# A change to a kernel

A Trainium2 kernel in raw Bass. Each change is traced through the code before it is run; then its result is given, and at the end why.

## The kernel

This version passes the check below. Lines that stand in the diff are not repeated here, as marked.

~~~python
import concourse.bass as bass
from concourse import mybir
from contextlib import ExitStack
def cin_tower_kernel(nc, dense_ctx, ids, tables, w_top1, b_top1, w_top2, b_top2, w_top3,
                     w_cin0, w_cin1, w_cin2, y_out):
    fp32, bf16, i32 = mybir.dt.float32, mybir.dt.bfloat16, mybir.dt.int32
    ALU, ACT = mybir.AluOpType, mybir.ActivationFunctionType
    P = 128
    BATCH, FIELDS = ids.shape
    EMB = tables[0].shape[1]
    HID = w_cin1.shape[2]
    CTX = dense_ctx.shape[1]
    TOP1, TOP2 = w_top1.shape[1], w_top2.shape[1]
    BT = P
    TILES = BATCH // BT
    PAR = 2
    HALF = 512
    N = 2 * HALF
    DQ = HALF // BT
    ND = N // BT
    PARTS = 3
    SK = PARTS * FIELDS
    ROWS = FIELDS * HID // P
    ROTS = 5
# ... lines 25 to 52 stand in the diff
        eng.wait_ge(sem, value)
    with ExitStack() as ctx:
        def sb(name, shape, dt=fp32):
            return ctx.enter_context(nc.sbuf_tensor(name, shape, dt))
# ... lines 57 to 63 stand in the diff
        t1b = sb("t1b", [HID + CTX, TOP1])
        t2 = sb("t2", [P, TOP1 // P, TOP2])
        t3 = sb("t3", [P, TOP2 // P])
        b1 = sb("b1", [P, TOP1 // P])
        b2 = sb("b2", [P, TOP2 // P])
        ident = sb("ident", [P, P])
# ... lines 70 to 104 stand in the diff
        s_top = sem("s_top")
        s_idx = sem("s_idx")
        s_dense = sem("s_dense")
        s_ident0 = sem("s_ident0")
        s_ident = sem("s_ident")
        s_const = sem("s_const")
        s_sel = sem("s_sel")
        s_w0sum = sem("s_w0sum")
        s_gather = sem("s_gather")
        s_split = sem("s_split")
        s_add = [sem(f"s_add{n}") for n in range(1, 4)]
        s_parts = sem("s_parts")
# ... lines 117 to 122 stand in the diff
        s_x3 = sem("s_x3")
        s_sum1 = sem("s_sum1")
        s_sum2 = sem("s_sum2")
        s_sum3 = sem("s_sum3")
        s_tower = sem("s_tower")
        s_act = sem("s_act")
        s_y = sem("s_y")
        block = ctx.enter_context(nc.Block())
        @block.sync
        def _(sp):
            def load_tile(i):
                if not (isinstance(i, int) and i == 0):
# ... lines 135 to 148 stand in the diff
            load_dense(0)
            sp.dma_start(w1[:, :, :], w_cin1.rearrange("m h k -> (m h) k").rearrange("(t p) k -> p t k", p=P)).then_inc(s_w12, 16)
            sp.dma_start(w2[:, :, :], w_cin2.rearrange("m h k -> (m h) k").rearrange("(t p) k -> p t k", p=P)).then_inc(s_w12, 16)
            sp.wait_ge(s_wide, 64)
            for q in range(RQ):
                at = slice(q * FIELDS, (q + 1) * FIELDS)
                sp.dma_start(w0[at, :, :], bass.AP(w0_wide.tensor, q * HID, [
                    [(2 * FIELDS + 1) * HID, FIELDS], [RQ * HID, ROTS], [1, HID]])).then_inc(s_w0, 16)
                sp.dma_start(w0_mirror[at, :, :], bass.AP(w0_tall.tensor, q * FIELDS * HID, [
                    [(FIELDS + 1) * HID, FIELDS], [RQ * FIELDS * HID, ROTS], [1, HID]])).then_inc(s_w0, 16)
            sp.dma_start(t1a[:, :], w_top1[0:P, :]).then_inc(s_top, 16)
            sp.dma_start(t1b[:, :], w_top1[P:, :]).then_inc(s_top, 16)
            sp.dma_start(t2[:, :, :], w_top2.rearrange("(t p) n -> p t n", p=P)).then_inc(s_top, 16)
            sp.dma_start(t3[:, :], w_top3.rearrange("(t p) o -> p (t o)", p=P),
                         allow_slow_non_contiguous=True).then_inc(s_top, 16)
            sp.dma_start(b1[:, :], b_top1.rearrange("(t p) -> p t", p=P),
                         allow_slow_non_contiguous=True).then_inc(s_top, 16)
# ... lines 166 to 177 stand in the diff
            nc.gpsimd.memset(zero[:, :], 0.0).then_inc(s_ident0, 1)
            zeros = zero[:, :].to_broadcast([P, FIELDS * EMB])
            nc.gpsimd.memset(ident[:, :], 0.0).then_inc(s_ident0, 1)
            pool.wait_ge(s_ident0, 2)
            nc.gpsimd.affine_select(out=ident[:, :], in_=ident[:, :], compare_op=ALU.not_equal, fill=1.0,
                                    base=0, pattern=[[-1, P]], channel_multiplier=1).then_inc(s_ident, 1)
            def gather(i):
                pool.drain()
                for f in range(FIELDS):
                    pool.indirect_dma_start(
                        out=emb[:, f * EMB:(f + 1) * EMB], out_offset=None, in_=tables[f],
# ... lines 189 to 194 stand in the diff
                pool.wait_ge(s_split, i * 3 + 2)
                nc.gpsimd.tensor_tensor(parts[:, 1, :], rest[:, :], zeros, ALU.add).then_inc(s_split, 1)
                pool.wait_ge(s_split, i * 3 + 3)
                nc.gpsimd.tensor_tensor(parts[:, 2, :], rest[:, :], parts[:, 1, :], ALU.subtract).then_inc(s_parts, 1)
            def sum_d(x, lo, layer, i, par, out, done):
# ... lines 200 to 206 stand in the diff
                pool.wait_ge(add, base + 2)
                a, b = t[r, HALF:HALF + BT], t[r, HALF + BT:HALF + q]
                if par == 0:
                    nc.gpsimd.tensor_tensor(half_sum[r, layer, :], a, b, ALU.add).then_inc(done, 1)
                else:
                    nc.gpsimd.tensor_tensor(t[r, 0:BT], a, b, ALU.add).then_inc(add, 1)
                    pool.wait_ge(add, base + 3)
                    nc.gpsimd.tensor_tensor(out, t[r, 0:BT], half_sum[r, layer, :], ALU.add).then_inc(done, 1)
            def sum1(i, par, *also):
                pool.drain()
# ... lines 217 to 223 stand in the diff
                    pool.wait_ge(sem_, value)
                pool.wait_ge(s_x2, i * PAR + par + 1)
                sum_d(x2, HID, 1, i, par, za[HID:P, :], s_sum2)
            def sum3(i, par, *also):
                pool.drain()
                for sem_, value in also:
# ... lines 230 to 259 stand in the diff
            dve.wait_ge(s_ident, 1)
            nc.vector.tensor_copy(ident_h[:, :], ident[:, :])
            nc.vector.tensor_tensor(fold[:, :], ident[0:SK, 0:FIELDS], ident[0:SK, FIELDS:2 * FIELDS],
                                    ALU.add).then_inc(s_const, 1)
            dve.wait_ge(s_const, 1)
            for c in range(2):
# ... lines 266 to 340 stand in the diff
                if stage == 1:
                    pe.wait_ge(s_sum1, (i + 1) * PAR)
                    pe.wait_ge(s_sum2, (i + 1) * PAR)
                    pe.wait_ge(s_sum3, (i + 1) * PAR)
                    for m in range(TOP1 // P):
                        cols = slice(m * P, (m + 1) * P)
                        nc.tensor.matmul(tower[:, cols], t1a[:, cols], za[:, :], start=True, stop=False)
                        mm = nc.tensor.matmul(tower[:, cols], t1b[:, cols], zb[:, :], start=False, stop=True)
                if stage == 2:
                    for m in range(TOP2 // P):
                        cols = slice(m * P, (m + 1) * P)
                        for k in range(TOP1 // P):
                            mm = nc.tensor.matmul(tower[:, cols], t2[:, k, cols], h1[:, k, :],
                                                  start=(k == 0), stop=(k == TOP1 // P - 1))
                if stage == 3:
                    for k in range(TOP2 // P):
                        mm = nc.tensor.matmul(tower[0:1, 0:BT], t3[:, k:k + 1], h2[:, k, :],
                                              start=(k == 0), stop=(k == TOP2 // P - 1))
# ... lines 359 to 403 stand in the diff
                period(i, 0)
                period(i, 1)
            period(TILES - 1, 0)
            period(TILES - 1, 1, last=True)
            for stage in range(4):
# ... lines 409 to 444 stand in the diff
                    act.wait_ge(s_sum3, p)
                for c in range(2):
                    done = nc.scalar.activation(x3[:, c * HALF:(c + 1) * HALF], acc2[c * HID:(c + 1) * HID, :], ACT.Relu)
                done.then_inc(s_x3, 1)
            def tower_step(i, stage):
                act.wait_ge(s_tower, i * 4 + stage + 1)
                if stage == 0:
                    done = nc.scalar.activation(zb[HID:HID + CTX, :], tower[0:CTX, 0:BT], ACT.Copy)
                if stage == 1:
                    for m in range(TOP1 // P):
                        done = nc.scalar.activation(h1[:, m, :], tower[:, m * P:(m + 1) * P], ACT.Relu, bias=b1[:, m:m + 1])
                if stage == 2:
                    for m in range(TOP2 // P):
                        done = nc.scalar.activation(h2[:, m, :], tower[:, m * P:(m + 1) * P], ACT.Relu, bias=b2[:, m:m + 1])
                if stage == 3:
                    done = nc.scalar.activation(yv[:, :], tower[0:1, 0:BT], ACT.Copy)
# ... lines 461 to 487 stand in the diff
            with act.Fori(1, TILES - 1) as i:
                period(i, 0)
                period(i, 1)
            period(TILES - 1, 0)
            period(TILES - 1, 1, last=True)
            relu3(TILES * PAR - 1, last=True)
            for stage in range(4):
                tower_step(TILES - 1, stage)
def kernel(**inputs):
    import numpy as np
    import concourse.bacc as bacc
    from concourse.bass_utils import run_bass_kernel_spmd
    nc = bacc.Bacc("TRN2", target_bir_lowering=False, num_devices=1)
    arrays, aps = {}, {}
    for name, value in inputs.items():
        a = np.ascontiguousarray(value)
        arrays[f"in_{name}"] = a
        aps[name] = nc.dram_tensor(f"in_{name}", a.shape, mybir.dt.from_np(a.dtype), kind="ExternalInput").ap()
    batch, fields = inputs["ids"].shape
    y = nc.dram_tensor("out_y", (batch, 1), mybir.dt.float32, kind="ExternalOutput").ap()
    cin_tower_kernel(nc, aps["dense_ctx"], aps["ids"], [aps[f"tbl_{f}"] for f in range(fields)],
                     aps["W_top1"], aps["b_top1"], aps["W_top2"], aps["b_top2"], aps["W_top3"],
                     aps["L0_rec_W0"], aps["L0_rec_W1"], aps["L0_rec_W2"], y)
    return run_bass_kernel_spmd(nc, [arrays], core_ids=[0]).results[0]["out_y"]
~~~

## The check

Each version is built for the chip and then run in the instruction-level simulator with its race detector on. The run must end, and the outputs must be finite and agree with the reference within bounds. A version can fail by a data race, a semaphore race, a deadlock, NaN or inf, wrong values, a read of memory that it has not written, or a refusal by the build. The simulator fills memory that was never written with NaN and refuses most reads of bytes that still belong to an earlier tile.

## Change 1, to the kernel above

~~~diff
--- before.py
+++ after.py
@@ -25,28 +25,51 @@
     RQ = P // FIELDS
     NROT = ROTS * RQ
     SYM = FIELDS - NROT
-    A0, B0, C0 = 0, ROWS, ROWS + ROTS
-    STEPS = 2 * ROWS + ROTS
+    DMA_ROWS = 12
+    GROUP = 4
+    GROUPS = DMA_ROWS // GROUP
+    AHEAD = 4
+    N0, C0 = ROWS - AHEAD, ROWS
+    STEPS = 2 * ROWS
     RING = 4
-    EARLY = 11
     JOBS = [[] for _ in range(STEPS)]
-    for k in range(ROWS - EARLY):
-        JOBS[A0 + k].append(("row", EARLY + k))
-    JOBS[A0 + 6].append(("stack", 0))
-    for k in range(1 + ROTS):
-        JOBS[A0 + 8 + k].append(("rot", k))
-    for t in range(EARLY):
-        JOBS[C0 + (3 * t) // 2].append(("row", t))
-    PER_PERIOD = ROWS + 1 + 1 + ROTS
-    FIRST_JOBS = [("stack", 0)] + [("rot", k) for k in range(1 + ROTS)] + [("row", t) for t in range(EARLY)]
-    TOWER_AT = {7: 0, 17: 1, 20: 2, 23: 3}
+    for t in range(DMA_ROWS, ROWS):
+        at = C0 + t + 2
+        JOBS[at % STEPS].append(("row", t, 1 if at < STEPS else 0))
+    JOBS[C0 + 1].append(("stack", 0, 2))
+    JOBS[C0 + 3].append(("field", 0, 2))
+    for k in range(ROTS):
+        JOBS[C0 + 4 + 2 * k].append(("rot", k, 2))
+    SUM0_AT = {s: s for s in range(ROTS)}
+    PROLOGUE = [("stack", 0, 0), ("field", 0, 0)] + [("rot", k, 0) for k in range(ROTS)]
+    LATER = [("row", t, 0) for t in range(DMA_ROWS, ROWS) if C0 + t + 2 < STEPS]
+    FIRST_JOBS = [list(x) for x in JOBS]
+    FIRST_JOBS[1].append(("stack", 0, 1))
+    FIRST_JOBS[2].append(("field", 0, 1))
+    for k in range(ROTS):
+        FIRST_JOBS[3 + k].append(("rot", k, 1))
+    FIRST_SUM0_AT = {5 + k: k for k in range(ROTS)}
+    TOWER_AT = {9: 0, 12: 1, 15: 2, 18: 3}
+    PERIODS = TILES * PAR
+    def jobs_of(p, s):
+        found = FIRST_JOBS[s] if p == 0 else JOBS[s]
+        return [(kind, k, up) for kind, k, up in found if p is None or p + up < PERIODS]
+    NUMBER = {}
+    for kind, k, p in PROLOGUE + LATER:
+        NUMBER[kind, k, p] = len(NUMBER)
+    for p in range(PERIODS):
+        for s in range(STEPS):
+            for kind, k, up in jobs_of(p, s):
+                NUMBER[kind, k, p + up] = len(NUMBER)
+    PER_PERIOD = sum(len(x) for x in JOBS)
+    def job_no(kind, k, p):
+        return NUMBER[kind, k, p] if isinstance(p, int) else NUMBER[kind, k, 4] + (p - 4) * PER_PERIOD
+    def job_buffer(kind, k, par, p):
+        return job_no(kind, k, p if isinstance(p, int) else 4 + par) % 2
     def step_no(p, s, last=False):
-        return p * STEPS + ROTS + s - (ROTS if last and s >= C0 else 0)
-    def job_no(p, j):
-        return p * PER_PERIOD + len(FIRST_JOBS) + j
-    STACK_JOB, ROT_JOB, ROW_JOB = ROWS - EARLY, ROWS - EARLY + 1, ROWS - EARLY + 2 + ROTS
-    def row_job(p, t):
-        return job_no(p - 1, ROW_JOB + t) if t < EARLY else job_no(p, t - EARLY)
+        return p * STEPS + AHEAD + s - (AHEAD if last and s >= C0 else 0)
+    def slot(par, t):
+        return par * DMA_ROWS + t if t < DMA_ROWS else DMA_ROWS + t
     def wait_for(eng, sem, value):
         if isinstance(value, int) and value <= 0:
             return
@@ -57,7 +80,6 @@
         def sem(name):
             return ctx.enter_context(nc.semaphore(name))
         w0 = sb("w0", [P, ROTS, HID])
-        w0_mirror = sb("w0_mirror", [P, ROTS, HID])
         w1 = sb("w1", [P, ROWS, HID])
         w2 = sb("w2", [P, ROWS, HID])
         t1a = sb("t1a", [P, TOP1])
@@ -70,35 +92,39 @@
         ident_h = sb("ident_h", [P, P], bf16)
         fold = sb("fold", [SK, FIELDS])
         unit = sb("unit", [SK, 2 * FIELDS], bf16)
-        sel_row = sb("sel_row", [SK, ROWS, P], bf16)
-        sel_rot = sb("sel_rot", [SK, 1 + ROTS, P], bf16)
+        sel_row = sb("sel_row", [SK, ROWS - DMA_ROWS, P], bf16)
+        sel_rot = sb("sel_rot", [SK, ROTS, P], bf16)
+        row_col = sb("row_col", [FIELDS, 2, HID])
         idx = sb("idx", [P, FIELDS], i32)
         emb = sb("emb", [P, FIELDS * EMB])
         zero = sb("zero", [P, 1])
-        rest = sb("rest", [P, FIELDS * EMB])
         parts = sb("parts", [P, PARTS, FIELDS * EMB], bf16)
         dense = sb("dense", [P, CTX])
-        stack = sb("stack", [SK, N], bf16)
-        rows = sb("rows", [P, ROWS, N])
-        rots = sb("rots", [P, 1 + ROTS, N])
-        prod = sb("prod", [P, RING + 1, N])
-        x1 = sb("x1", [P, N])
+        stack = [sb(f"stack{n}", [SK, N], bf16) for n in range(2)]
+        x3_field = sb("x3_field", [HID + FIELDS, N])
+        x3, field = x3_field[0:HID, :], x3_field[HID:HID + FIELDS, :]
+        rows = sb("rows", [P, DMA_ROWS + ROWS, N])
+        squares = sb("squares", [P, ROTS, N])
+        prod = sb("prod", [P, RING, N])
+        x1 = [sb(f"x1{n}", [P, N]) for n in "ab"]
         x2 = sb("x2", [P, N])
-        x3 = sb("x3", [HID, N])
-        tmp = [sb(f"tmp{n}", [P, HALF + HALF // 2]) for n in range(1, 4)]
+        tmp = sb("tmp", [P, HALF + HALF // 2])
+        rest = tmp[:, 0:FIELDS * EMB]
         half_sum = sb("half_sum", [P, 3, BT])
         za = sb("za", [P, BT])
         zb = sb("zb", [HID + CTX, BT])
         h1 = sb("h1", [P, TOP1 // P, BT])
+        w0_mirror = h1[:, :, :].rearrange("p m b -> p (m b)")[:, 0:ROTS * HID].rearrange("p (t k) -> p t k", k=HID)
         h2 = sb("h2", [P, TOP2 // P, BT])
         yv = sb("yv", [1, BT])
         spread = [ctx.enter_context(nc.psum_tensor(f"spread{i}", [P, N], fp32)) for i in range(2)]
         acc0 = ctx.enter_context(nc.psum_tensor("acc0", [P, HALF], fp32))
-        acc1 = ctx.enter_context(nc.psum_tensor("acc1", [P, HALF], fp32))
+        acc1 = [ctx.enter_context(nc.psum_tensor(f"acc1{n}", [P, HALF], fp32)) for n in "ab"]
         acc2 = ctx.enter_context(nc.psum_tensor("acc2", [P, HALF], fp32))
-        tower = ctx.enter_context(nc.psum_tensor("tower", [P, HALF], fp32))
+        tower = acc0
         w0_wide = nc.dram_tensor("w0_wide", [FIELDS, 2 * FIELDS, HID], fp32, kind="Internal").ap()
         w0_tall = nc.dram_tensor("w0_tall", [2 * FIELDS, FIELDS, HID], fp32, kind="Internal").ap()
+        field_dram = nc.dram_tensor("field_dram", [2, FIELDS, N], fp32, kind="Internal").ap()
         s_wide = sem("s_wide")
         s_w0 = sem("s_w0")
         s_w12 = sem("s_w12")
@@ -117,6 +143,10 @@
         s_spread = sem("s_spread")
         s_copied = sem("s_copied")
         s_prod = sem("s_prod")
+        s_field = sem("s_field")
+        s_rows = [sem(f"s_rows{g}") for g in range(GROUPS)]
+        s_sum0 = sem("s_sum0")
+        s_w0loads = sem("s_w0loads")
         s_used = sem("s_used")
         s_x1 = sem("s_x1")
         s_x2 = sem("s_x2")
@@ -135,14 +165,29 @@
                     sp.wait_ge(s_gather, i * FIELDS * 16)
                 sp.dma_start(idx[:, :], ids[bass.ts(i, BT), :]).then_inc(s_idx, 16)
             def load_dense(i):
-                if not (isinstance(i, int) and i == 0):
-                    sp.wait_ge(s_tower, (i - 1) * 4 + 1)
                 sp.dma_start(dense[:, :], dense_ctx[bass.ts(i, BT), :]).then_inc(s_dense, 16)
             def store(i):
                 sp.wait_ge(s_act, (i + 1) * 4)
                 sp.dma_start(y_out[bass.ts(i, BT), :].rearrange("b o -> o b"), yv[:, :]).then_inc(s_y, 16)
                 sp.wait_ge(s_y, (i + 1) * 16)
+            def field_out(p, par):
+                sp.wait_ge(s_copied, job_no("field", 0, p) + 1)
+                sp.dma_start(field_dram[par, :, :], field[:, :]).then_inc(s_field, 16)
+                sp.wait_ge(s_field, (p + 1) * 16)
+            def rows_in(p, par):
+                for g in range(GROUPS):
+                    if g > 0 and not (isinstance(p, int) and p < 2):
+                        sp.wait_ge(s_prod, step_no(p - 2, C0 + g * GROUP + GROUP - 1) + 1)
+                    first = slot(par, g * GROUP)
+                    for c in range(2):
+                        src = bass.AP(field_dram.tensor, (par * FIELDS + 2 * g * GROUP + c) * N,
+                                      [[0, HID], [2 * N, GROUP], [1, N]])
+                        sp.dma_start(rows[c * HID:(c + 1) * HID, first:first + GROUP, :], src).then_inc(s_rows[g], 16)
             load_tile(0)
+            sp.dma_start(prod[0:FIELDS, 0:2, :].rearrange("a x y -> a (x y)"),
+                         w_cin0.rearrange("a b k -> a (b k)")).then_inc(s_w0loads, 16)
+            sp.dma_start(prod[0:FIELDS, 2:4, :].rearrange("b x y -> b (x y)").rearrange("b (a k) -> b a k", k=HID),
+                         w_cin0.rearrange("a b k -> b a k")).then_inc(s_w0loads, 16)
             for c in range(2):
                 sp.dma_start(w0_wide[:, c * FIELDS:(c + 1) * FIELDS, :], w_cin0).then_inc(s_wide, 16)
                 sp.dma_start(w0_tall[c * FIELDS:(c + 1) * FIELDS, :, :], w_cin0).then_inc(s_wide, 16)
@@ -166,12 +211,28 @@
             sp.dma_start(b2[:, :], b_top2.rearrange("(t p) -> p t", p=P),
                          allow_slow_non_contiguous=True).then_inc(s_top, 16)
             load_tile(1)
-            with sp.Fori(1, TILES - 1) as i:
-                load_tile(i + 1)
-                store(i - 1)
-                load_dense(i)
-            store(TILES - 2)
-            load_dense(TILES - 1)
+            for p in range(2):
+                field_out(p, p)
+                rows_in(p, p)
+            def turn(i, ids_too=True, first=False, last=False):
+                if ids_too and not first:
+                    load_tile(i + 2)
+                if not last:
+                    field_out(i * PAR + 2, 0)
+                    rows_in(i * PAR + 2, 0)
+                if first:
+                    load_tile(2)
+                else:
+                    store(i - 1)
+                    load_dense(i)
+                if not last:
+                    field_out(i * PAR + 3, 1)
+                    rows_in(i * PAR + 3, 1)
+            turn(0, first=True)
+            with sp.Fori(1, TILES - 2) as i:
+                turn(i)
+            turn(TILES - 2, ids_too=False)
+            turn(TILES - 1, ids_too=False, last=True)
             store(TILES - 1)
         @block.gpsimd
         def _(pool):
@@ -189,6 +250,8 @@
                         in_offset=bass.IndirectOffsetOnAxis(ap=idx[:, f:f + 1], axis=0)).then_inc(s_gather, 16)
             def split(i):
                 pool.drain()
+                if not (isinstance(i, int) and i == 0):
+                    pool.wait_ge(s_spread, job_no("stack", 0, (i - 1) * PAR + 1) + 1)
                 nc.gpsimd.tensor_tensor(parts[:, 0, :], emb[:, :], zeros, ALU.add).then_inc(s_split, 1)
                 pool.wait_ge(s_split, i * 3 + 1)
                 nc.gpsimd.tensor_tensor(rest[:, :], emb[:, :], parts[:, 0, :], ALU.subtract).then_inc(s_split, 1)
@@ -200,7 +263,7 @@
                 r = slice(lo, lo + HID)
                 q = HALF // 2
                 add, base = s_add[layer], i * 5 + 2 * par
-                t = tmp[layer]
+                t = tmp
                 nc.gpsimd.tensor_tensor(t[r, 0:HALF], x[r, 0:HALF], x[r, HALF:N], ALU.add).then_inc(add, 1)
                 pool.wait_ge(add, base + 1)
                 nc.gpsimd.tensor_tensor(t[r, HALF:HALF + q], t[r, 0:q], t[r, q:HALF], ALU.add).then_inc(add, 1)
@@ -217,7 +280,7 @@
                 for sem_, value in also:
                     pool.wait_ge(sem_, value)
                 pool.wait_ge(s_x1, i * PAR + par + 1)
-                sum_d(x1, 0, 0, i, par, za[0:HID, :], s_sum1)
+                sum_d(x1[par], 0, 0, i, par, za[0:HID, :], s_sum1)
             def sum2(i, par, *also):
                 pool.drain()
                 for sem_, value in also:
@@ -230,30 +293,30 @@
                     pool.wait_ge(sem_, value)
                 pool.wait_ge(s_x3, i * PAR + par + 1)
                 sum_d(x3, 0, 2, i, par, zb[0:HID, :], s_sum3)
-            def turn(i, first=False, last=False):
+            def turn(i, more=True, first=False):
                 if not first:
                     sum3(i - 1, 1)
-                if last:
-                    sum1(i, 0)
+                sum1(i, 0)
+                sum2(i, 0)
+                sum3(i, 0)
+                if more:
+                    sum1(i, 1, (s_idx, (i + 3) * 16))
+                    gather(i + 2)
+                    sum2(i, 1, (s_gather, (i + 3) * FIELDS * 16))
+                    split(i + 2)
                 else:
-                    sum1(i, 0, (s_idx, (i + 2) * 16))
-                if not last:
-                    gather(i + 1)
-                    sum2(i, 0, (s_gather, (i + 2) * FIELDS * 16))
-                    split(i + 1)
-                else:
-                    sum2(i, 0)
-                sum3(i, 0)
-                sum1(i, 1)
-                sum2(i, 1)
-            pool.wait_ge(s_idx, 16)
-            gather(0)
-            pool.wait_ge(s_gather, FIELDS * 16)
-            split(0)
+                    sum1(i, 1)
+                    sum2(i, 1)
+            for i in range(2):
+                pool.wait_ge(s_idx, (i + 1) * 16)
+                gather(i)
+                pool.wait_ge(s_gather, (i + 1) * FIELDS * 16)
+                split(i)
             turn(0, first=True)
-            with pool.Fori(1, TILES - 1) as i:
+            with pool.Fori(1, TILES - 2) as i:
                 turn(i)
-            turn(TILES - 1, last=True)
+            turn(TILES - 2, more=False)
+            turn(TILES - 1, more=False)
             sum3(TILES - 1, 1)
         @block.vector
         def _(dve):
@@ -266,75 +329,98 @@
                 nc.vector.tensor_tensor(unit[:, c * FIELDS:(c + 1) * FIELDS], fold[:, :],
                                         ident[0:SK, 2 * FIELDS:3 * FIELDS], ALU.add).then_inc(s_const, 1)
             dve.wait_ge(s_const, 3)
-            nc.vector.tensor_copy(sel_rot[:, 0, :].rearrange("p (q m) -> p q m", q=RQ),
-                                  unit[:, 0:FIELDS].unsqueeze(1).to_broadcast([SK, RQ, FIELDS]))
             for j in range(NROT):
-                nc.vector.tensor_copy(sel_rot[:, 1 + j // RQ, (j % RQ) * FIELDS:(j % RQ + 1) * FIELDS],
-                                      unit[:, j:j + FIELDS])
+                nc.vector.tensor_tensor(sel_rot[:, j // RQ, (j % RQ) * FIELDS:(j % RQ + 1) * FIELDS],
+                                        unit[:, 0:FIELDS], unit[:, j:j + FIELDS], ALU.add)
             nc.vector.tensor_copy(sel_row[:, :, :].rearrange("p t (c h) -> p (t c) h", h=HID),
-                                  unit[:, 0:FIELDS].unsqueeze(2).to_broadcast([SK, FIELDS, HID])).then_inc(s_sel, 1)
+                                  unit[:, 2 * DMA_ROWS:FIELDS].unsqueeze(2)
+                                  .to_broadcast([SK, FIELDS - 2 * DMA_ROWS, HID])).then_inc(s_sel, 1)
             dve.wait_ge(s_w0, 2 * RQ * 16)
             for q in range(RQ):
                 at = slice(q * FIELDS, (q + 1) * FIELDS)
                 ts = [t for t in range(ROTS) if 1 <= t * RQ + q <= SYM]
                 span = slice(ts[0], ts[-1] + 1)
                 last = nc.vector.tensor_tensor(w0[at, span, :], w0[at, span, :], w0_mirror[at, span, :], ALU.add)
-            last.then_inc(s_w0sum, 1)
-            def pairs(p, k, n):
-                dve.wait_ge(s_copied, job_no(p - 1, ROT_JOB + 1 + k) + 1)
-                if k < RING:
-                    wait_for(dve, s_used, n - RING + 1)
-                nc.vector.tensor_tensor(prod[:, k, :], rots[:, 0, :], rots[:, 1 + k, :], ALU.mult).then_inc(s_prod, 1)
-            def outer(p, t, x, n, back=RING):
-                dve.wait_ge(s_copied, row_job(p, t) + 1)
-                wait_for(dve, s_used, n - back + 1)
-                nc.vector.tensor_tensor(prod[:, t % RING, :], rows[:, t, :], x[:, :], ALU.mult).then_inc(s_prod, 1)
-            def period(p, last=False):
-                dve.wait_ge(s_x1, p + 1)
+            last.then_inc(s_const, 1)
+            dve.wait_ge(s_w0loads, 32)
+            for c in range(2):
+                nc.vector.tensor_reduce(row_col[:, c, :], prod[0:FIELDS, 2 * c:2 * c + 2, :]
+                                        .rearrange("a x y -> a (x y)").rearrange("a (b k) -> a k b", k=HID),
+                                        mybir.AxisListType.X, ALU.add).then_inc(s_const, 1)
+            dve.wait_ge(s_const, 6)
+            nc.vector.tensor_scalar(w0[:, :, :], w0[:, :, :], 0.5, None, ALU.mult).then_inc(s_const, 1)
+            nc.vector.tensor_tensor(row_col[:, 0, :], row_col[:, 0, :], row_col[:, 1, :], ALU.add).then_inc(s_const, 1)
+            dve.wait_ge(s_const, 8)
+            nc.vector.scalar_tensor_tensor(out=w0[0:FIELDS, 0, :], in0=row_col[:, 0, :], scalar=-0.125,
+                                           in1=w0[0:FIELDS, 0, :], op0=ALU.mult, op1=ALU.add).then_inc(s_w0sum, 1)
+            def outer(p, par, layer, t, n):
+                if layer == 1 and t >= DMA_ROWS:
+                    dve.wait_ge(s_copied, job_no("row", t, p) + 1)
+                if layer == 1 and t < DMA_ROWS and t % GROUP == 0:
+                    dve.wait_ge(s_rows[t // GROUP], (p + 1) * 32)
+                if layer == 1 and t == 0:
+                    dve.wait_ge(s_x1, p + 1)
+                if layer == 2 and t == 0:
+                    dve.wait_ge(s_x2, p + 1)
+                wait_for(dve, s_used, n - RING + 1)
+                nc.vector.tensor_tensor(prod[:, t % RING, :], rows[:, slot(par, t), :],
+                                        x1[par][:, :] if layer == 1 else x2[:, :], ALU.mult).then_inc(s_prod, 1)
+            def period(i, par, last=False):
+                p = i * PAR + par
+                for t in range(AHEAD, ROWS):
+                    outer(p, par, 1, t, step_no(p, t - AHEAD))
+                if not last:
+                    for t in range(AHEAD):
+                        outer(p + 1, 1 - par, 1, t, step_no(p, N0 + t))
                 for t in range(ROWS):
-                    outer(p, t, x1, step_no(p, A0 + t))
-                if not last:
-                    for k in range(ROTS):
-                        pairs(p + 1, k, step_no(p, B0 + k))
-                dve.wait_ge(s_x2, p + 1)
-                for t in range(ROWS):
-                    outer(p, t, x2, step_no(p, C0 + t, last), RING + (t < RING and not last))
-            for k in range(ROTS):
-                pairs(0, k, k)
-            period(0)
-            period(1)
+                    outer(p, par, 2, t, step_no(p, C0 + t, last))
+            for t in range(AHEAD):
+                outer(0, 0, 1, t, t)
+            period(0, 0)
+            period(0, 1)
             with dve.Fori(1, TILES - 1) as i:
-                period(i * PAR)
-                period(i * PAR + 1)
-            period(TILES * PAR - 2)
-            period(TILES * PAR - 1, last=True)
+                period(i, 0)
+                period(i, 1)
+            period(TILES - 1, 0)
+            period(TILES - 1, 1, last=True)
         @block.tensor
         def _(pe):
-            def spread_job(kind, k, n, buf, par):
-                wait_for(pe, s_copied, n if (kind, k) == ("rot", 0) else n - 1)
-                out = spread[buf]
+            def job(kind, k, p, par):
+                n = job_no(kind, k, p)
+                wait_for(pe, s_copied, job_no("stack", 0, p) + 1 if kind == "field" else n - 1)
+                out = spread[job_buffer(kind, k, par, p)]
                 if kind == "stack":
                     lhs = parts[:, :, :].rearrange("b s (m d) -> b s m d", d=EMB)
                     for d in range(ND):
                         last = nc.tensor.matmul(out[0:SK, d * BT:(d + 1) * BT], lhs[:, :, :, par * ND + d],
                                                 ident_h[:, :], start=True, stop=True)
                 else:
-                    sel = sel_row if kind == "row" else sel_rot
+                    if kind == "row":
+                        sel = sel_row[:, k - DMA_ROWS, :]
+                    else:
+                        sel = unit[:, 0:FIELDS] if kind == "field" else sel_rot[:, k, :]
+                    m = FIELDS if kind == "field" else P
                     for c in range(2):
                         cols = slice(c * HALF, (c + 1) * HALF)
-                        last = nc.tensor.matmul(out[:, cols], sel[:, k, :], stack[:, cols], start=True, stop=True)
+                        last = nc.tensor.matmul(out[0:m, cols], sel, stack[par][:, cols], start=True, stop=True)
                 last.then_inc(s_spread, 1)
-            def contract(acc, w, buf, n, first, last):
+            def contract(acc, w, operand, first, last):
+                for c in range(2):
+                    mm = nc.tensor.matmul(acc[c * HID:(c + 1) * HID, :], w, operand[:, c * HALF:(c + 1) * HALF],
+                                          start=first, stop=last)
+                return mm
+            def layer0(k, p):
+                pe.wait_ge(s_copied, job_no("rot", k, p) + 1)
+                mm = contract(acc0, w0[:, k, :], squares[:, k, :], k == 0, k == ROTS - 1)
+                if k == ROTS - 1:
+                    mm.then_inc(s_sum0, 1)
+            def outer(w, t, acc, n):
                 pe.wait_ge(s_prod, n + 1)
-                for c in range(2):
-                    mm = nc.tensor.matmul(acc[c * HID:(c + 1) * HID, :], w, prod[:, buf, c * HALF:(c + 1) * HALF],
-                                          start=first, stop=last)
-                mm.then_inc(s_used, 1)
-            def layer0(k, n):
-                contract(acc0, w0[:, k, :], k, n, k == 0, k == ROTS - 1)
+                contract(acc, w[:, t, :], prod[:, t % RING, :], t == 0, t == ROWS - 1).then_inc(s_used, 1)
             def tower_step(i, stage):
                 if stage == 0:
                     pe.wait_ge(s_dense, (i + 1) * 16)
+                    wait_for(pe, s_x1, min((i + 1) * PAR + 2, PERIODS) if isinstance(i, int) else (i + 1) * PAR + 2)
                     mm = nc.tensor.matmul(tower[0:CTX, 0:BT], dense[:, :], ident[:, :], start=True, stop=True)
                 else:
                     pe.wait_ge(s_act, i * 4 + stage)
@@ -359,45 +445,44 @@
                 mm.then_inc(s_tower, 1)
             def period(i, par, first=False, last=False):
                 p = i * PAR + par
-                j = 0
                 for s in range(STEPS):
-                    n = step_no(p, s, last)
-                    if s < B0:
-                        if s == A0:
+                    if s < N0:
+                        outer(w1, s + AHEAD, acc1[par], step_no(p, s))
+                    elif s < C0:
+                        if s == N0:
                             wait_for(pe, s_x2, p)
-                        contract(acc1, w1[:, s, :], s % RING, n, s == 0, s == ROWS - 1)
-                    elif s < C0:
                         if not last:
-                            if s == B0:
-                                pe.wait_ge(s_x1, p + 1)
-                            layer0(s - B0, n)
+                            outer(w1, s - N0, acc1[1 - par], step_no(p, s))
                     else:
                         if s == C0:
                             wait_for(pe, s_x3, p)
-                        contract(acc2, w2[:, s - C0, :], (s - C0) % RING, n, s == C0, s == STEPS - 1)
-                    for kind, k in JOBS[s]:
-                        now = s < ROWS - EARLY
-                        if last and not now:
-                            continue
-                        if kind == "stack" and par == 1:
+                        outer(w2, s - C0, acc2, step_no(p, s, last))
+                    for kind, k, up in jobs_of(p if isinstance(p, int) else None, s):
+                        if kind == "stack" and par == 0 and up == PAR:
                             pe.wait_ge(s_parts, i + 2)
-                        spread_job(kind, k, job_no(p, j), (PER_PERIOD * par + j) % 2, par if now else 1 - par)
-                        j += 1
+                        job(kind, k, p + up, (par + up) % 2)
+                    k = (FIRST_SUM0_AT if first else SUM0_AT).get(s)
+                    if k is not None and not last:
+                        if k == 0:
+                            pe.wait_ge(s_x1, p + 1)
+                            if par == 1 and not first and not (isinstance(i, int) and i == 0):
+                                pe.wait_ge(s_act, i * 4)
+                        layer0(k, p + 1)
                     if par == 0 and not first and s in TOWER_AT:
                         tower_step(i - 1, TOWER_AT[s])
             pe.wait_ge(s_sel, 1)
             pe.wait_ge(s_parts, 1)
-            for n in range(3):
-                spread_job(*FIRST_JOBS[n], n, n % 2, 0)
+            for kind, k, p in PROLOGUE:
+                job(kind, k, p, p)
             pe.wait_ge(s_w0sum, 1)
             for k in range(ROTS):
-                if k + 1 < ROTS:
-                    spread_job(*FIRST_JOBS[3 + k], 3 + k, (3 + k) % 2, 0)
-                layer0(k, k)
-            for n in range(2 + ROTS, len(FIRST_JOBS)):
-                spread_job(*FIRST_JOBS[n], n, n % 2, 0)
+                layer0(k, 0)
+            for kind, k, p in LATER:
+                job(kind, k, p, p)
             pe.wait_ge(s_w12, 32)
             pe.wait_ge(s_top, 6 * 16)
+            for t in range(AHEAD):
+                outer(w1, t, acc1[0], t)
             period(0, 0, first=True)
             period(0, 1)
             with pe.Fori(1, TILES - 1) as i:
@@ -409,36 +494,42 @@
                 tower_step(TILES - 1, stage)
         @block.scalar
         def _(act):
-            def copy_job(kind, k, n, buf, p):
+            def job(kind, k, p, par):
+                n = job_no(kind, k, p)
+                got = spread[job_buffer(kind, k, par, p)]
                 act.wait_ge(s_spread, n + 1)
                 if kind == "stack":
-                    nc.scalar.activation(stack[:, :], spread[buf][0:SK, :], ACT.Copy).then_inc(s_copied, 1)
+                    done = nc.scalar.activation(stack[par][:, :], got[0:SK, :], ACT.Copy)
+                elif kind == "field":
+                    if not (isinstance(p, int) and p == 0):
+                        act.wait_ge(s_field, p * 16)
+                    done = nc.scalar.activation(field[:, :], got[0:FIELDS, :], ACT.Copy)
                 elif kind == "rot":
-                    if not (isinstance(p, int) and p == 0):
-                        wait_for(act, s_prod, ROTS if isinstance(p, int) and p == 1 else step_no(p - 2, B0 + ROTS - 1) + 1)
-                    nc.scalar.activation(rots[:, k, :], spread[buf][:, :], ACT.Copy).then_inc(s_copied, 1)
+                    wait_for(act, s_sum0, p)
+                    done = nc.scalar.activation(squares[:, k, :], got[:, :], ACT.Square)
                 else:
                     if not (isinstance(p, int) and p == 0):
                         act.wait_ge(s_prod, step_no(p - 1, C0 + k) + 1)
-                    nc.scalar.activation(rows[:, k, :], spread[buf][:, :], ACT.Copy).then_inc(s_copied, 1)
+                    done = nc.scalar.activation(rows[:, slot(par, k), :], got[:, :], ACT.Copy)
+                done.then_inc(s_copied, 1)
             def relu_twice(x, acc, done):
                 for c in range(2):
                     for h in range(2):
                         last = nc.scalar.activation(x[h * HID:(h + 1) * HID, c * HALF:(c + 1) * HALF],
                                                     acc[c * HID:(c + 1) * HID, :], ACT.Relu)
                 last.then_inc(done, 1)
-            def relu1(p, n):
-                act.wait_ge(s_used, n + 1)
-                if not (isinstance(p, int) and p == 0):
-                    act.wait_ge(s_prod, step_no(p - 1, A0 + ROWS - 1) + 1)
-                    act.wait_ge(s_sum1, p)
-                relu_twice(x1, acc0, s_x1)
-            def relu2(p):
-                act.wait_ge(s_used, step_no(p, A0 + ROWS - 1) + 1)
+            def relu1(p, par):
+                act.wait_ge(s_sum0, p + 1)
+                if not (isinstance(p, int) and p < 2):
+                    act.wait_ge(s_prod, step_no(p - 2, N0 - 1) + 1)
+                    act.wait_ge(s_sum1, p - 1)
+                relu_twice(x1[par], acc0, s_x1)
+            def relu2(p, par):
+                act.wait_ge(s_used, step_no(p, N0 - 1) + 1)
                 if not (isinstance(p, int) and p == 0):
                     act.wait_ge(s_prod, step_no(p - 1, STEPS - 1) + 1)
                     act.wait_ge(s_sum2, p)
-                relu_twice(x2, acc1, s_x2)
+                relu_twice(x2, acc1[par], s_x2)
             def relu3(p, last=False):
                 act.wait_ge(s_used, step_no(p, STEPS - 1, last) + 1)
                 if not (isinstance(p, int) and p == 0):
@@ -461,27 +552,23 @@
                 done.then_inc(s_act, 1)
             def period(i, par, first=False, last=False):
                 p = i * PAR + par
-                j = 0
+                sum0_at = FIRST_SUM0_AT if first else SUM0_AT
                 for s in range(STEPS):
                     if s == 0 and not first:
                         relu3(p - 1)
-                    if s == B0 - 1:
-                        relu2(p)
-                    if s == C0 - 1 and not last:
-                        relu1(p + 1, step_no(p, s))
-                    for kind, k in JOBS[s]:
-                        now = s < ROWS - EARLY
-                        if last and not now:
-                            continue
-                        copy_job(kind, k, job_no(p, j), (PER_PERIOD * par + j) % 2, p if now else p + 1)
-                        j += 1
+                    if s == N0 - 1:
+                        relu2(p, par)
+                    for kind, k, up in jobs_of(p if isinstance(p, int) else None, s):
+                        job(kind, k, p + up, (par + up) % 2)
+                    if sum0_at.get(s) == ROTS - 1 and not last:
+                        relu1(p + 1, 1 - par)
                     if par == 0 and not first and s in TOWER_AT:
                         tower_step(i - 1, TOWER_AT[s])
-            for n in range(2 + ROTS):
-                copy_job(*FIRST_JOBS[n], n, n % 2, 0)
-            relu1(0, ROTS - 1)
-            for n in range(2 + ROTS, len(FIRST_JOBS)):
-                copy_job(*FIRST_JOBS[n], n, n % 2, 0)
+            for kind, k, p in PROLOGUE:
+                job(kind, k, p, p)
+            relu1(0, 0)
+            for kind, k, p in LATER:
+                job(kind, k, p, p)
             act.wait_ge(s_top, 6 * 16)
             period(0, 0, first=True)
             period(0, 1)
~~~

### Trace

1. The hunks, in order.
- Constants: `DMA_ROWS`, `GROUP`, `AHEAD`, `NUMBER`, `slot` are new; `JOBS` and `step_no` change.
- SBUF: `rows` grows. `squares`, `row_col`, `x3_field` and the doubled `stack` and `x1` are added. `tmp` is shared, `rest` aliases it, and `w0_mirror` aliases `h1`.
- PSUM: two `acc1`, and `tower = acc0`. DRAM: `field_dram`. Semaphores: `s_field`, `s_rows[g]`, `s_sum0`, `s_w0loads`.
- SP: `field_out` and `rows_in` are added, `load_dense` loses its wait, and the turns are new.
- Pool: two tiles are gathered ahead. `split` waits on `s_spread`.
- DVE: w0 is rewritten for squares, with a new step order. PE and ACT follow the same job and step order.

2. Shapes. The parts ending on quadrants and `EMB` covering `PAR*ND` fit FIELDS 32, HID 64, EMB 16, though the inputs are not printed. Then ROWS=16, RQ=4, NROT=20, SYM=12, SK=96, N0=12, C0=16, STEPS=32. PSUM uses 4 banks for `spread`, 1 for `acc0`, 2 for `acc1` and 1 for `acc2`, which is 8. `rows` is 28*4 KiB = 112 KiB, `squares` 20, `prod` 16, and the rest about 55. This is below the roughly 208 KiB usable. `field` sits at partitions 64:96, a legal start.

3. Job numbers. Jobs fall at s=0,1 (rows 14,15), 17 (stack, up 2), 19 (field), 20,22,24,26,28 (rots), and 30,31 (rows 12,13, up 1), so PER_PERIOD=11. The prologue is 0..6 and LATER 7,8. Period 0 gives row14=9, row15=10, stack1=11, field1=12, rots 13..17, stack2=18, field2=19, and row12 for p=1 =25. By hand, period 2 gives row12 for p=3 =47 and period 3 gives row12 for p=4 =58. The symbolic form gives 58-11=47. Eleven is odd, so buffer parity flips with `par`, as `job_buffer` computes. In the last Fori trip p+2 = PERIODS-1, so no job is dropped. Numbers agree.

4. Math of squares. Rotation 0 has selection 2, so the square is 4x². The coefficient wanted on x² is 2W_ii - R/2, where R is the row sum plus the column sum. Divided by 4 this is 0.5W_ii - R/8. The code multiplies by 0.5 and adds -0.125*R. `s_const` runs 3, 4, then 5,6 (reduces), then 7,8, matching the waits of 6 and 8. Closed.

5. Does `tower = acc0` collide? Tower stage 0 waits `s_x1` for 2i+2, the relu1 that reads acc0 in period 2i after s=4. `layer0` in the odd period waits `s_act, i * 4`. The even period waits `s_x1, p + 1`. These waits order both directions.

6. Are za and x1 safe, now that x1 for 2i+1 is ready at s=4 of period 2i while tower stage 1 for i-1 reads za at s=12? `sum1(i, 1)` follows `sum3(i, 0)`, which waits for the relu3 at ACT period 2i+1, after tower step s=18. Closed. x1[par] is rewritten after `step_no(p - 2, N0 - 1) + 1` products and `s_sum1` p-1, so both readers are done.

7. Squares, stack, row slots. Rot copies for p wait `s_sum0` >= p, so layer0 of p-1 is finished. The stack for p+2 at s=17 comes after rows 14 and 15 of p at s=0,1. ACT row writes wait for product C0+k of p-1. `split(1)` waits `s_spread` >= 12, reached at PE period 0 s=1, which needs nothing later from Pool, so no cycle appears. `parts` is safe.

8. Does `rows_in` group 0 overwrite rows without a wait? Slots of period p-2, t=0..3, are read at steps 16..19. The field job for p is emitted at s=19 of p-2, after PE waits for product 19. ACT copies after it, and SP waits `s_copied`. That chain covers t=3. Groups 1 and 2 wait for their products at steps 23 and 27. `field_dram[par]` is overwritten by field_out(p+2) from s=19 of period p, after DVE waited for all groups of p. Data reuse is ordered.

9. Are the increments of `s_rows[g]` ordered with the waits? Each `rows_in` adds 32 to each group in two DMAs. DVE does `dve.wait_ge(s_rows[t // GROUP], (p + 1) * 32)`. Start-up: rows_in(0) is issued, then `field_out(1, 1)` waits `s_copied` >= 13. Field 1 is PE's job at period 0 s=2, after outer t=6, meaning `s_prod` >= 7. DVE reaching t=6 has waited on groups 0 and 1, not group 2 (t=8). rows_in(1,1) has no wait for p<2, so its two group 2 DMAs can be issued while the p=0 group 2 DMAs are unobserved. The wait for 32 can be met by one DMA of p=0 and one of p=1.

10. Middle trip. rows_in(p+1) for g=1 waits for product 23 of period p-1, and for g=2 product 27 of p-1. DVE waits on `s_rows[1]` for p at t=4, which is step 0 of period p, and on `s_rows[2]` at step 4. Both are later than the issue of p+1's increments. Group 0 is different: t=0 of p is at step 12 of p-1, before the field job at s=19, so it closes. Groups 1 and 2 stay open in every trip.

11. Does anything else order them? SP never waits on `s_rows`. It waits on `s_field` for field_out(p+1), issued after rows_in(p). "DMA: Bandwidth & Descriptors" in the Trainium skill says completion is not FIFO per issuing engine, and that two DMAs in flight sharing one semaphore can satisfy a wait early. It also says a semaphore write is strongly ordered after earlier writes of that SDMA engine. With both shapes spread over 16 engines, the full `s_field` count may imply on silicon that rows_in(p) landed. That is an indirect order which the code's semaphores do not express. The other DMA semaphores waited on at intermediate values (`s_idx`, `s_gather`, `s_field`, `s_dense`, `s_y`) are ordered by an observed count or its consumer before the next increment.

12. Remaining SP order. `store(i-1)` waits `s_act` 4i, reached at period 2i s=18, and it precedes `load_dense(i)`, so the removed `s_tower` wait is covered. `load_tile(i + 2)` waits for the gathers of i+1, done in Pool's previous turn. No deadlock appears.

13. Weighing. Arithmetic, space, counts and data reuse close. What stays open is `s_rows[1]` and `s_rows[2]`, whose next-period increments are not ordered with the current wait, first at p=0/1 for group 2. The forecast is a semaphore race there, with doubt only over whether same-queue completion counts as order.

Verdict before the run: it fails with a semaphore race (chance of passing: 42 in 100).

### Result

The version passed the check.

## Why change 1 passed

A near version deadlocked:

~~~text
DeadlockException: Deadlock detected!
simulate(): machine quiescent with 8 timeline(s) still parked — deadlock:
  Core 0: PE waits for PL, PL waits for PE.
  The program has branches, so an instruction said to be still to come may never run.
  Core 0: PE is stuck at I-1709 (EventSemaphore, just before kernel.py:400): s_parts (Sem116) is 1 and must be >= 2. PL I-514 (TensorTensor, kernel.py:264) would add 1, but comes 4 instructions after I-507, where PL is stuck; 2 more instructions would add to it.
[cut]
~~~

From that version to this one:

~~~diff
--- before.py
+++ after.py
@@ -166,6 +166,4 @@
                 sp.dma_start(idx[:, :], ids[bass.ts(i, BT), :]).then_inc(s_idx, 16)
             def load_dense(i):
-                if not (isinstance(i, int) and i == 0):
-                    sp.wait_ge(s_tower, (i - 1) * 4 + 1)
                 sp.dma_start(dense[:, :], dense_ctx[bass.ts(i, BT), :]).then_inc(s_dense, 16)
             def store(i):
@@ -175,12 +173,9 @@
             def field_out(p, par):
                 sp.wait_ge(s_copied, job_no("field", 0, p) + 1)
-                if not (isinstance(p, int) and p < 2):
-                    for g in range(GROUPS):
-                        sp.wait_ge(s_rows[g], (p - 1) * 32)
                 sp.dma_start(field_dram[par, :, :], field[:, :]).then_inc(s_field, 16)
                 sp.wait_ge(s_field, (p + 1) * 16)
             def rows_in(p, par):
                 for g in range(GROUPS):
-                    if not (isinstance(p, int) and p < 2):
+                    if g > 0 and not (isinstance(p, int) and p < 2):
                         sp.wait_ge(s_prod, step_no(p - 2, C0 + g * GROUP + GROUP - 1) + 1)
                     first = slot(par, g * GROUP)
@@ -256,4 +251,6 @@
             def split(i):
                 pool.drain()
+                if not (isinstance(i, int) and i == 0):
+                    pool.wait_ge(s_spread, job_no("stack", 0, (i - 1) * PAR + 1) + 1)
                 nc.gpsimd.tensor_tensor(parts[:, 0, :], emb[:, :], zeros, ALU.add).then_inc(s_split, 1)
                 pool.wait_ge(s_split, i * 3 + 1)
@@ -315,6 +312,4 @@
                 gather(i)
                 pool.wait_ge(s_gather, (i + 1) * FIELDS * 16)
-                if i == 1:
-                    pool.wait_ge(s_spread, job_no("stack", 0, 1) + 1)
                 split(i)
             turn(0, first=True)
@@ -464,5 +459,5 @@
                         outer(w2, s - C0, acc2, step_no(p, s, last))
                     for kind, k, up in jobs_of(p if isinstance(p, int) else None, s):
-                        if kind == "stack" and par == 0:
+                        if kind == "stack" and par == 0 and up == PAR:
                             pe.wait_ge(s_parts, i + 2)
                         job(kind, k, p + up, (par + up) % 2)
~~~

The place that could most easily have broken is the start-up handshake over `parts`. `split(1)` may overwrite tile 0's parts only after the period 1 stack job, so Pool waits for `job_no("stack", 0, 1) + 1`, which is 12, on `s_spread`. PE emits that job in period 0 at s=1, from `FIRST_JOBS`, with up=1. It still reads tile 0, so `s_parts` at 1 is enough.

The condition `up == PAR` keeps the wait for `i + 2` away from this job. The near version had only `par == 0`, so PE demanded `s_parts` >= 2 before emitting job 11, while Pool waited for that job before the `split(1)` that raises `s_parts`. The message shows this cycle: PE at I-1709 with `s_parts` 1, Pool at I-507, before I-514. That I-507 is the `s_spread` wait is likely; the message does not name its semaphore.

Now PE first waits for 2 at s=17, for stack 2, after job 11 is out. In steady state `split(i + 2)` waits for the stack of period 2i+3, emitted at s=17 of period 2i+1. PE needs the new parts at s=17 of period 2i+2. The rule is a cyclic wait, taken from the code and the message.

The trace in hindsight. Steps 9 to 11 went wrong, and with them the weighing in step 13, which forecast a semaphore race from `s_rows[1]` and `s_rows[2]`. Step 9 took `rows_in(1,1)` as unordered after `rows_in(0)`, yet between them stands `sp.wait_ge(s_field, (p + 1) * 16)` for a later DMA of the same SP queue. Step 11 saw this and set it aside as order the semaphores "do not express".

The DMA page says each engine's semaphore write lands after all earlier writes of that engine. With the step 2 shapes (FIELDS 32, HID 64, both assumed) `field_out` and `rows_in` each use 16 engines. The full `s_field` count therefore covers the earlier `s_rows` increments. The page's warning on completion order concerns a later DMA with smaller k. How the checker models this is not printed; the pass fits that order and settles nothing about the chip.

Step 7 closed the `split(1)` cycle with "needs nothing later from Pool" but never quoted `up == PAR`, the line that makes it true. It also left the symbolic `split(i + 2)` waits unchecked. The recounted job numbers are right.

To carry over. When DMAs of successive rounds share a semaphore, check whether the issuer waits in between for a later DMA of the same queue on the same 16 engines before calling a race. When start-up jobs join a steady loop, check that each guarded wait fires only for the job that needs new data.
